# Rescheduling the down-projection weight loads, hidden-row maxima and one ternary clamp around the gated MLP phase

A Trainium2 kernel in raw Bass, reviewed for correctness before it was run.

## The reference

~~~python
import numpy as np
import jax
import jax.numpy as jnp
def _softmax(x, axis=-1):
    return jax.nn.softmax(x, axis=axis)
def _gelu(x):
    return jax.nn.gelu(x, approximate=True)
def _silu(x):
    return jax.nn.silu(x)
def _sigmoid(x):
    return jax.nn.sigmoid(x)
def _layernorm(x, axis=-1, eps=1e-05):
    m = jnp.mean(x, axis=axis, keepdims=True)
    v = jnp.var(x, axis=axis, keepdims=True)
    return (x - m) / jnp.sqrt(v + eps)
def _scatter_add(tgt, idx, src, axis=0):
    return tgt.at[idx].add(src)
def _segment_sum(src, seg, n):
    return jax.ops.segment_sum(src, seg, n)
kernel_name = 'mk_perceiver_d1_seqx_r2_6412f3'
def setup_inputs(seed: int=0):
    np.random.seed(seed)
    _w = jnp.asarray
    def _rec_inputs():
        import jax
        import jax.numpy as jnp
        _rk = jax.random.key(seed)
        x = 7.22e-05 + 1 * jax.random.normal(jax.random.fold_in(_rk, 1), (1, 512, 1024), jnp.float32)
        _lenS = 512 - jax.random.randint(jax.random.fold_in(_rk, 7), (1,), 0, max(1, 512 // 4) + 1, jnp.int32)
        _lenS2 = 8192 - jax.random.randint(jax.random.fold_in(_rk, 8), (1,), 0, max(1, 8192 // 4) + 1, jnp.int32)
        _ctx_512P = jax.random.normal(jax.random.fold_in(_rk, 11), (1, 16, 256), jnp.float32)
        _ctx_512c = jax.random.dirichlet(jax.random.fold_in(_rk, 511), 0.3 * jnp.ones((16,), jnp.float32), (1, 8192))
        _ctx_512t = jnp.einsum('bsk,bkd->bsd', _ctx_512c, _ctx_512P)
        _ctx_512t = _ctx_512t * jax.lax.rsqrt(jnp.mean(jnp.square(_ctx_512t)) + 1e-12) * 0.953939
        ctx_512 = -0.000514642 + 1.00011 * (_ctx_512t + 0.3 * jax.random.normal(jax.random.fold_in(_rk, 611), (1, 8192, 256), jnp.float32))
        return (x, ctx_512)
    x, ctx_512 = _rec_inputs()
    def _L0_xattn_setup():
        import jax, jax.numpy as jnp
        import numpy as np
        B, S, H, NH, L = (2, 1024, 1024, 16, 256)
        HD = H // NH
        key = jax.random.key(seed)
        k1, k2, k3, k4, k5 = jax.random.split(key, 5)
        scale = 0.02
        return {'q': jax.random.normal(k1, (B, S, H), dtype=jnp.float32), 'latent_kv': jax.random.normal(k2, (B, S, L), dtype=jnp.float32), 'Wq': jax.random.normal(k3, (H, H), dtype=jnp.float32) * scale, 'Wkv_expand': jax.random.normal(k4, (2 * H, L), dtype=jnp.float32) * scale, 'Wout': jax.random.normal(k5, (H, H), dtype=jnp.float32) * scale}
    _L0_xattn_all = _L0_xattn_setup()
    _L0_xattn_in = {k: v for k, v in _L0_xattn_all.items() if k in ('Wq', 'Wkv_expand', 'Wout')}
    del _L0_xattn_all
    def _L0_attn_setup():
        import jax, jax.numpy as jnp
        import numpy as np
        EPS_NORM = 1e-08
        EPS_Q = 1e-05
        def rms_norm(x, w):
            var = jnp.mean(x * x, axis=-1, keepdims=True)
            return x * jax.lax.rsqrt(var + EPS_NORM) * w
        def activation_quant(x):
            scale = 127.0 / jnp.clip(jnp.max(jnp.abs(x), axis=-1, keepdims=True), EPS_Q, None)
            return jnp.clip(jnp.round(x * scale), -128, 127) / scale
        def weight_quant(w):
            scale = 1.0 / jnp.clip(jnp.mean(jnp.abs(w)), EPS_Q, None)
            return jnp.clip(jnp.round(w * scale), -1, 1) / scale
        def bitlinear(x, w, norm_w):
            xn = rms_norm(x, norm_w)
            xq = xn + jax.lax.stop_gradient(activation_quant(xn) - xn)
            wq = w + jax.lax.stop_gradient(weight_quant(w) - w)
            return jnp.einsum('bsh,oh->bso', xq, wq)
        key = jax.random.key(seed)
        k1, k2, k3 = jax.random.split(key, 3)
        H, I = (1024, 2816)
        x = jax.random.normal(k1, (4, 1024, H), dtype=jnp.float32)
        w_gate = jax.random.normal(k2, (2 * I, H), dtype=jnp.float32) * (1.0 / np.sqrt(H))
        w_down = jax.random.normal(k3, (H, I), dtype=jnp.float32) * (1.0 / np.sqrt(I))
        norm_gate = jnp.ones((H,), dtype=jnp.float32)
        norm_down = jnp.ones((I,), dtype=jnp.float32)
        return {'x': x, 'w_gate': w_gate, 'norm_gate': norm_gate, 'w_down': w_down, 'norm_down': norm_down}
    _L0_attn_all = _L0_attn_setup()
    _L0_attn_in = {k: v for k, v in _L0_attn_all.items() if k in ('w_gate', 'norm_gate', 'w_down', 'norm_down')}
    del _L0_attn_all
    def _L0_ffn_setup():
        import jax, jax.numpy as jnp
        import numpy as np
        B, S, D = (4, 1024, 1024)
        E, F, K = (8, 512, 2)
        SF = 512
        EPS = 1e-06
        def _rmsnorm(x, w, eps=EPS):
            var = jnp.mean(x * x, axis=-1, keepdims=True)
            return x * jax.lax.rsqrt(var + eps) * w
        key = jax.random.key(seed)
        ks = jax.random.split(key, 9)
        g = lambda k, shape, scale: jax.random.normal(k, shape, jnp.float32) * scale
        return {'x': g(ks[0], (B, S, D), 1.0), 'rms_weight': jnp.ones((D,), jnp.float32), 'router_w': g(ks[1], (D, E), 0.02), 'w_gate': g(ks[2], (E, D, F), 0.02), 'w_up': g(ks[3], (E, D, F), 0.02), 'w_down': g(ks[4], (E, F, D), 0.02), 'sw_gate': g(ks[5], (D, SF), 0.02), 'sw_up': g(ks[6], (D, SF), 0.02), 'sw_down': g(ks[7], (SF, D), 0.02)}
    _L0_ffn_all = _L0_ffn_setup()
    _L0_ffn_in = {k: v for k, v in _L0_ffn_all.items() if k in ('rms_weight', 'router_w', 'w_gate', 'w_up', 'w_down', 'sw_gate', 'sw_up', 'sw_down')}
    del _L0_ffn_all
    return {'x': x, 'ctx_512': ctx_512, 'L0_xattn_Wq': _L0_xattn_in['Wq'], 'L0_xattn_Wkv_expand': _L0_xattn_in['Wkv_expand'], 'L0_xattn_Wout': _L0_xattn_in['Wout'], 'L0_attn_w_gate': _L0_attn_in['w_gate'], 'L0_attn_norm_gate': _L0_attn_in['norm_gate'], 'L0_attn_w_down': _L0_attn_in['w_down'], 'L0_attn_norm_down': _L0_attn_in['norm_down'], 'L0_ffn_rms_weight': _L0_ffn_in['rms_weight'], 'L0_ffn_router_w': _L0_ffn_in['router_w'], 'L0_ffn_w_gate': _L0_ffn_in['w_gate'], 'L0_ffn_w_up': _L0_ffn_in['w_up'], 'L0_ffn_w_down': _L0_ffn_in['w_down'], 'L0_ffn_sw_gate': _L0_ffn_in['sw_gate'], 'L0_ffn_sw_up': _L0_ffn_in['sw_up'], 'L0_ffn_sw_down': _L0_ffn_in['sw_down']}
def reference(x, ctx_512, L0_xattn_Wq, L0_xattn_Wkv_expand, L0_xattn_Wout, L0_attn_w_gate, L0_attn_norm_gate, L0_attn_w_down, L0_attn_norm_down, L0_ffn_rms_weight, L0_ffn_router_w, L0_ffn_w_gate, L0_ffn_w_up, L0_ffn_w_down, L0_ffn_sw_gate, L0_ffn_sw_up, L0_ffn_sw_down):
    import jax
    import jax.numpy as jnp
    def _L0_xattn_ref(q, latent_kv, Wq, Wkv_expand, Wout):
        import jax, jax.numpy as jnp
        import numpy as np
        B, S, H, NH, L = (2, 1024, 1024, 16, 256)
        HD = H // NH
        b, sq, _ = q.shape
        sk = latent_kv.shape[1]
        qp = q @ Wq.T
        kv = latent_kv @ Wkv_expand.T
        k, v = jnp.split(kv, 2, axis=-1)
        qh = qp.reshape(b, sq, NH, HD).transpose(0, 2, 1, 3)
        kh = k.reshape(b, sk, NH, HD).transpose(0, 2, 1, 3)
        vh = v.reshape(b, sk, NH, HD).transpose(0, 2, 1, 3)
        inv_sqrt_d = 1.0 / jnp.sqrt(jnp.float32(HD))
        scores = jnp.einsum('bhqd,bhkd->bhqk', qh, kh) * inv_sqrt_d
        causal = jnp.tril(jnp.ones((sq, sk), dtype=bool))
        scores = jnp.where(causal, scores, jnp.finfo(scores.dtype).min)
        attn = jax.nn.softmax(scores, axis=-1)
        out = jnp.einsum('bhqk,bhkd->bhqd', attn, vh)
        out = out.transpose(0, 2, 1, 3).reshape(b, sq, H)
        return out @ Wout.T
    def _L0_attn_ref(x, w_gate, norm_gate, w_down, norm_down):
        import jax, jax.numpy as jnp
        import numpy as np
        EPS_NORM = 1e-08
        EPS_Q = 1e-05
        def rms_norm(x, w):
            var = jnp.mean(x * x, axis=-1, keepdims=True)
            return x * jax.lax.rsqrt(var + EPS_NORM) * w
        def activation_quant(x):
            scale = 127.0 / jnp.clip(jnp.max(jnp.abs(x), axis=-1, keepdims=True), EPS_Q, None)
            return jnp.clip(jnp.round(x * scale), -128, 127) / scale
        def weight_quant(w):
            scale = 1.0 / jnp.clip(jnp.mean(jnp.abs(w)), EPS_Q, None)
            return jnp.clip(jnp.round(w * scale), -1, 1) / scale
        def bitlinear(x, w, norm_w):
            xn = rms_norm(x, norm_w)
            xq = xn + jax.lax.stop_gradient(activation_quant(xn) - xn)
            wq = w + jax.lax.stop_gradient(weight_quant(w) - w)
            return jnp.einsum('bsh,oh->bso', xq, wq)
        y = bitlinear(x, w_gate, norm_gate)
        gate, up = jnp.split(y, 2, axis=-1)
        h = gate * jax.nn.sigmoid(gate) * up
        return bitlinear(h, w_down, norm_down)
    def _L0_ffn_ref(x, rms_weight, router_w, w_gate, w_up, w_down, sw_gate, sw_up, sw_down):
        import jax, jax.numpy as jnp
        import numpy as np
        B, S, D = (4, 1024, 1024)
        E, F, K = (8, 512, 2)
        SF = 512
        EPS = 1e-06
        def _rmsnorm(x, w, eps=EPS):
            var = jnp.mean(x * x, axis=-1, keepdims=True)
            return x * jax.lax.rsqrt(var + eps) * w
        b, s, d = x.shape
        e = router_w.shape[1]
        h = _rmsnorm(x, rms_weight)
        ht = h.reshape(-1, d)
        t = ht.shape[0]
        logits = ht @ router_w
        probs = jax.nn.softmax(logits, axis=-1)
        topv, topi = jax.lax.top_k(probs, K)
        topv = topv / jnp.sum(topv, axis=-1, keepdims=True)
        w_dense = jnp.zeros((t, e), ht.dtype).at[jnp.arange(t)[:, None], topi].set(topv)
        g = jnp.einsum('td,edf->tef', ht, w_gate)
        u = jnp.einsum('td,edf->tef', ht, w_up)
        eo = jnp.einsum('tef,efd->ted', jax.nn.silu(g) * u, w_down)
        moe = jnp.einsum('te,ted->td', w_dense, eo)
        sh = jax.nn.silu(ht @ sw_gate) * (ht @ sw_up) @ sw_down
        return (moe + sh).reshape(b, s, d)
    x = x + _L0_xattn_ref(_layernorm(x, axis=-1), ctx_512, L0_xattn_Wq, L0_xattn_Wkv_expand, L0_xattn_Wout)
    x = x + _L0_attn_ref(_layernorm(x, axis=-1), L0_attn_w_gate, L0_attn_norm_gate, L0_attn_w_down, L0_attn_norm_down)
    x = x + _L0_ffn_ref(_layernorm(x, axis=-1), L0_ffn_rms_weight, L0_ffn_router_w, L0_ffn_w_gate, L0_ffn_w_up, L0_ffn_w_down, L0_ffn_sw_gate, L0_ffn_sw_up, L0_ffn_sw_down)
    return x
_drawn_inputs = setup_inputs
def setup_inputs(seed=0):
    import zlib
    import numpy as np
    out = dict(_drawn_inputs(seed))
    spreads = {'L0_attn_norm_gate': (1.0, 0.2),
     'L0_attn_norm_down': (1.0, 0.2),
     'L0_ffn_rms_weight': (1.0, 0.2)}
    factors = {}
    for name, (base, spread) in spreads.items():
        noise = np.random.default_rng([zlib.crc32(name.encode()), seed]).standard_normal(out[name].shape)
        drawn = base * np.exp(spread * noise) if base else spread * noise
        out[name] = jnp.asarray(drawn.astype(out[name].dtype))
    for name, factor in factors.items():
        out[name] = (out[name] * factor).astype(out[name].dtype)
    return out
~~~

## The kernel before

This version passed the check below.

Parts that the change does not touch are left out, as marked.

~~~python
from contextlib import ExitStack
import concourse.bass as bass
from concourse import mybir
P = 128
TOK, DM, LAT = 512, 1024, 256
NT = TOK // P
KD = DM // P
KL = LAT // P
NH, HD = 16, 64
NPAIR = NH // 2
FB, KB = 2816, 22
GC, GW = 11, 256
NE, FE, KE = 8, 512, 4
NGRP = NE + 1
RAW = 2048
NABS = 2 * GC + GC
NS = 3
R = 160
TAIL_R = R - P
MAXT = NS + NE + (2 * TOK - 1) // R
XT_TILES = MAXT + 2
HEAD = ((0, 0), (0, 1), (0, 2), (1, 0), (1, 1), (1, 2), (0, 3), (1, 3))
BLK0 = NS - 1
GATHER = (XT_TILES - BLK0) * R
DRAM_TILES = MAXT + NT + 2
NZERO = (XT_TILES - NS) * R // (P // 2)
TB = (0, 1)
TB_FIRST = (4, 5)
GBK = (0, 1, 3, 4)
AB = (2, 5)
HB3 = ((4, 5), (6, 1), (2, 3), (6, 1))
VB = ((6, 7, 0, 1), (2, 3, 4, 5))
WO_SLOTS = (4, 3, 0, 2)
WO_IN = (6, 8, 9, 8)
YB = ((6, 0), (1, 2), (4, 5), (3, 7))
ZB = (0, 1, 4, 3)
WQA = 6
WARM = 20
HGRP = ((0, 8), (8, 16), (16, 22))
WO_ORDER = (0, 1, 3, 2)
M_FIRST = (2, 3, 4, 5, 0, 1)
TAIL = ((9, 0), (9, 1), (10, 0), (10, 1), (9, 2), (9, 3), (10, 2), (10, 3))
DORD = (0, 2, 1, 3, 6, 7, 8, 9, 10)
RORD = (0, 2, 1, 3, 4, 5, 6, 7, 8, 9, 10)
HTB = ((4, 5, 4), (4, 5, 4), (4, 5, 6), (4, 5, 6))
HTW = ((None, None, 1), (3, None, 4), (6, 5, None), (7, 8, 9))
MAGIC = 12582912.0
RSQRT0 = 1597463007
HBLK = [(3, 0), (2, 512), (0, 896), (1, 1024)]
SOFF = dict(HBLK)
TBLK = [(0, 0), (1, 512), (3, 896), (2, 1024)]
TOFF = dict(TBLK)
STRIP = 1280
MBLK = ((384, 128, True), (768, 256, True), (1152, 128, True))
f32, f32r, bf16 = mybir.dt.float32, mybir.dt.float32r, mybir.dt.bfloat16
i16, i32, u32 = mybir.dt.int16, mybir.dt.int32, mybir.dt.uint32
ALU, ACT, AX = mybir.AluOpType, mybir.ActivationFunctionType, mybir.AxisListType
def program(nc, x, ctxT, wv, wqk, wo, wbit, n_gate, n_down, n_rms, wrt, wmoe, out, rows_dram):
    es = ExitStack()
    with es:
        sem_names = []
        def sem(name):
            sem_names.append(name)
            return es.enter_context(nc.semaphore(name))
# ... lines 65 to 77 left out
        XRES = keep("XRES", [P, NT, DM], f32)
        IDF = keep("IDF", [P, P], f32)
        IDB = keep("IDB", [P, P], bf16)
        MASK = keep("MASK", [P, 2 * P], bf16)
        TRI = keep("TRI", [P, P], bf16)
        ONEB = keep("ONEB", [P, P], bf16)
        ONEF = keep("ONEF", [P, P], f32)
        CST = keep("CST", [P, 4], f32)
        BN = keep("BN", [P, NT, 2, 6], f32)
        MV = keep("MV", [P, NT, 2], f32)
        SM = keep("SM", [P, 128], f32)
        ACCW = keep("ACCW", [P, NABS], f32)
        IOTA8 = keep("IOTA8", [P, 8], f32)
        CNT = keep("CNT", [1, 32], i32)
        SLOT = keep("SLOT", [P, 2, NT], i32)
        RT = keep("RT", [P, 512], f32)
        M0B = keep("M0B", [P, 2, NT, 8], bf16)
        MSB = keep("MSB", [P, NT, 8], bf16)
        I8 = keep("I8", [P, NT, 8], u32)
        BH = keep("BH", [P, NT, 7, 6], f32)
        MVH = keep("MVH", [P, NT, 2], f32)
        AMAX = keep("AMAX", [P, 7, NT], f32)
        SEED = keep("SEED", [P, 4], i32)
        NM = RT[:, 0:8].rearrange("p (a b) -> p a b", a=2)
        RS = RT[:, 8:16].rearrange("p (a b) -> p a b", a=2)
        RSI = RT[:, 16:24].rearrange("p (a b) -> p a b", a=2)
        WS = RT[:, 24:26]
        MC = RT[:, 26:28]
        SW = RT[:, 28:30]
        E1 = RT[:, 32:36].rearrange("p (a b) -> p a b", b=1)
        WT = RT[:, 36:48].rearrange("p (a b) -> p a b", b=NT)
        LG = RT[:, 64:96].rearrange("p (a b) -> p a b", b=8)
        M8 = RT[:, 96:128].rearrange("p (a b) -> p a b", b=8)
        I8F = RT[:, 128:160].rearrange("p (a b) -> p a b", b=8)
        CTF = RT[:, 160:192]
        NEF = RT[:, 192:200]
        AT = RT[:, 200:232].rearrange("p (a b) -> p a b", b=8)
        SLM = RT[:, 232:296].rearrange("p (k t e) -> p k t e", k=2, t=NT)
        SLF = RT[:, 296:304]
        POS = RT[:, 304:344]
        WR = keep("WR", [P, KD, 8], f32)
        start = keep.at
        a = Region(start)
        XTH = a("XTH", [P, KD, TOK], f32r)
        XTL = a("XTL", [P, KD, TOK], f32r)
        CTH = a("CTH", [P, KL, TOK], f32r)
        CTL = a("CTL", [P, KL, TOK], f32r)
        OTH = a("OTH", [P, KD, TOK], f32r)
        OTL = a("OTL", [P, KD, TOK], f32r)
        WQH = a("WQH", [P, KD + KL, P], f32r)
        WQL = a("WQL", [P, KD + KL, P], f32r)
        QH = a("QH", [P, TOK], f32r)
        QL = a("QL", [P, TOK], f32r)
        KH = a("KH", [P, TOK], f32r)
        KLo = a("KLo", [P, TOK], f32r)
        VH = a("VH", [P, NT, 3, HD], f32r)
        VL = a("VL", [P, NT, 3, HD], f32r)
        PTH = [a(f"PTH{h}", [P, STRIP], f32r) for h in range(2)]
        PTL = [a(f"PTL{h}", [P, STRIP], f32r) for h in range(2)]
        V = a("V", [P, NT, DM], f32)
        PR = [a(f"PR{h}", [P, STRIP], f32) for h in range(2)]
        RA = [a(f"RA{j}", [P, RAW], f32) for j in range(5)]
        CTX = nc.alloc_sbuf_tensor_at("CTX", [P, KL, TOK], f32, offset=V.manual_sbuf_range[0])
        WVH = nc.alloc_sbuf_tensor_at("WVH", [P, KL, DM], f32r, offset=OTH.manual_sbuf_range[0])
        WVL = nc.alloc_sbuf_tensor_at("WVL", [P, KL, DM], f32r, offset=OTL.manual_sbuf_range[0])
        XN = [nc.alloc_sbuf_tensor_at(f"XN{t}", [P, DM], f32, offset=T.manual_sbuf_range[0])
              for t, T in enumerate((PR[0], PR[1], QH, KH))]
        w = [Region(T.manual_sbuf_range[0]) for T in (XTH, XTL, V, CTH, WQH)]
        WOH = [w[m](f"WOH{m}", [P, 2, DM], f32r) for m in range(4)]
        WOL = [w[m + m // 3](f"WOL{m}", [P, 2, DM], f32r) for m in range(4)]
        last = Region(a.at)
        ZERO = last("ZERO", [P, DM // 2], f32)
        RX = [nc.alloc_sbuf_tensor_at(f"RX{j}", [P, RAW], f32, offset=T[0].manual_sbuf_range[0])
# ... lines 151 to 155 left out
        TX = [nc.alloc_sbuf_tensor_at(f"TX{c}", [P, KD, 2 * GW], bf16, offset=T.manual_sbuf_range[0])
# ... lines 157 to 161 left out
        HQ = b("HQ", [P, FB], bf16)
        b.at = start + 38912
        HB = b("HB", [P, NT, FB], f32)
        TG = [b(f"TG{s}", [P, KD, 2 * GW], bf16) for s in range(2)]
        z = Region(b.at)
        TD2 = b("TD2", [P, KB - 16, DM], bf16)
        HQT = [b(f"HQT{s}", [P, KB, P], bf16) for s in range(2)]
        ND = b("ND", [P, FB], f32)
        XQ = b("XQ", [P, KD, TOK], bf16)
        RD = b("RD", [P, RAW], f32)
        SG = [b(f"SG{t}", [P, GW], f32) for t in range(2)]
# ... lines 173 to 175 left out
        Z = [z(f"Z{s}", [P, DM], f32) for s in range(2)]
        ZQ = [z(f"ZQ{s}", [P, DM], bf16) for s in range(2)]
        NG = z("NG", [P, DM], f32)
        JUNK = at("JUNK", [P, RAW], bf16, 83968)
        RB = RA[1:]
        c = Region(start)
        WH, WL = [None] * 3, [None] * 3
        WH[1:] = [c(f"WH{m}", [P, RAW * 2], f32r) for m in (1, 2)]
        HTH = c("HTH", [P, KE, P], f32r)
        HTL = c("HTL", [P, KE, P], f32r)
        SI = c("SI", [P, FE], f32)
        XT = nc.alloc_sbuf_tensor_at("XT", [P, KD, TAIL_R], f32, offset=HTH.manual_sbuf_range[0] + 4 * KE * 2 * R)
# ... lines 188 to 190 left out
        EX = c("EX", [P, KD, 2, R], f32r)
        UT = c("UT", [P, 3, R], f32)
        HX = nc.alloc_sbuf_tensor_at("HX", [P, KE, 2 * R], f32r, offset=HTH.manual_sbuf_range[0])
# ... lines 194 to 198 left out
        RC = RB + [c(f"RC{j}", [P, RAW], f32) for j in (4, 5)]
        H3 = c("H3", [P, NT, DM], f32)
        assert c.at == RA[1].manual_sbuf_range[0]
        HE = Region(a.at)("HE", [P, FE], f32)
        SR = Region(a.at)("SR", [P, KE, R], f32)
        kept = Region(H3.manual_sbuf_range[0])
        HTKH = kept("HTKH", [P, KE, P], f32r)
        HTKL = kept("HTKL", [P, KE, P], f32r)
        YS = kept("YS", [P, DM], f32)
        XG = kept("XG", [P, DM], f32)
        XY = kept("XY", [P, DM], f32)
        XTAIL, YTAIL = slice(0, TAIL_R), slice(TAIL_R, 2 * TAIL_R)
        RB16 = [RB[j][:, :].bitcast(i16)[:, 0:RAW] for j in range(4)]
        RD2 = nc.alloc_sbuf_tensor_at("RD2", [P, RAW], f32, offset=HQT[0].manual_sbuf_range[0])
        RIN = {i: nc.alloc_sbuf_tensor_at(f"RIN{i}", [P, RAW], f32, offset=T.manual_sbuf_range[0] + at)
# ... lines 214 to 217 left out
        NR = r("NR", [P, DM], f32)
# ... lines 219 to 222 left out
        GA = g("GA", [P, NT, DM], f32)
        GB = g("GB", [P, NT, DM], f32)
        BK = [es.enter_context(nc.psum_tensor(f"BK{i}", [P, 1536 if i in (0, 3) else 512], f32))
              for i in (0, 3, 6, 7)]
        STR = BK[0:2]
        bank = [BK[i // 3][:, i % 3 * 512:i % 3 * 512 + 512] if i < 6 else BK[i - 4][:, :] for i in range(8)]
        S = {}
# ... lines 230 to 256 left out
        def three(e, dst, pairs, first, last):
            m, n = None, len(pairs)
            for i, (sh, sl, mh, ml) in enumerate(pairs):
                for j, (st, mv) in enumerate(((sh, mh), (sh, ml), (sl, mh))):
                    m = e.matmul(dst, st, mv, start=first and i == 0 and j == 0, stop=last and i == n - 1 and j == 2)
            return m
        def highs(e, dst, pairs, first=True):
            for i, (sh, mh, ml) in enumerate(pairs):
                e.matmul(dst, sh, mh, start=first and i == 0, stop=False)
                e.matmul(dst, sh, ml, start=False, stop=False)
        def lows(e, dst, pairs):
# ... lines 268 to 289 left out
        def group_of(e, gi):
            e_n = CNT[0:1, bass.ds(gi, 1)] if not isinstance(gi, int) else CNT[0:1, gi:gi + 1]
            e_t = CNT[0:1, bass.ds(gi + 10, 1)] if not isinstance(gi, int) else CNT[0:1, gi + 10:gi + 11]
            return e.value_load(e_n, min_val=1, max_val=NT), e.value_load(e_t, min_val=NS, max_val=MAXT - 1)
        def waits(e, *pairs):
# ... lines 295 to 331 left out
        def _(e):
# ... lines 333 to 340 left out
            def qk_load(c):
                e.wait_ge(free_a[0], c + 1)
                src = wqk[c] if isinstance(c, int) else wqk[bass.ds(c, 1), :, :].rearrange("a p n -> p (a n)")
                e.dma_start(RA[0][:, 0:STRIP], src).then_inc(in_a[0], 16)
            def sum_load(j, chunk, uses):
                if uses is not None:
                    e.wait_ge(free_a[j], uses)
                src = wbit[chunk] if isinstance(chunk, int) else \
                    wbit[bass.ds(chunk, 1), :, :].rearrange("a p n -> p (a n)")
                e.dma_start(RA[j][:, :], src).then_inc(in_a[j], 16)
            def wo_load(m):
# ... lines 352 to 389 left out
            def bit_load(j, chunk, name, uses):
                e.wait_ge(s(name), uses)
                e.dma_start(RB[j][:, :], wbit[chunk]).then_inc(in_b[j], 16)
            def down_load(i, name):
                e.dma_start(down_raw(i)[:, :], wbit[2 * GC + i]).then_inc(s(name) if isinstance(name, str) else name, 16)
            e.wait_ge(s("wo_d"), 2)
            for n in range(4):
                bit_load(n, 4 + n, "tern", 1 + n)
            down_load(1, "raw_d")
            e.wait_ge(s("y_tile"), NT)
            e.dma_start(ND[:, :], n_down.partition_broadcast(P)).then_inc(s("nd_in"), 16)
            for n in range(4):
                bit_load(n, 8 + n, "tern_a", 1 + n)
            down_load(0, in_x[0])
            e.wait_ge(s("zq"), NT)
            down_load(2, in_x[1])
            down_load(3, "raw_e")
            down_load(8, "raw_8")
            for n in range(4):
                bit_load(n, 12 + n, "tern", 5 + n)
            for n in range(4):
                bit_load(n, 16 + n, "tern", 9 + n)
            for n in range(2):
                bit_load(n, 20 + n, "tern", 13 + n)
            for n in range(2):
                bit_load(2 + n, 2 * GC + 6 + n, "tern", 15 + n)
            for n in range(2):
                bit_load(n, 2 * GC + 4 + n, "tern", 17 + n)
            e.wait_ge(s("ternd"), DORD.index(1) + 1)
            down_load(9, "raw_d")
            bit_load(0, 2 * GC + 10, "tern_a", 5)
            e.wait_ge(s("h"), 8 + 4 * GC)
            e.dma_start(NR[:, :], n_rms.partition_broadcast(P)).then_inc(s("nr_in"), 16)
            def group_loads(gi, first):
                for j in (1, 2, 3, 0, 4, 5) if first else range(6):
                    if first and j < 4:
                        e.wait_ge(*((s("tern_a"), 6) if j == 1 else (s("ternd"), DORD.index((10, None, 6, 7)[j]) + 1)))
                    elif first:
                        e.wait_ge(s("d_pe"), 2 * NT)
                    else:
                        e.wait_ge(free_c[j], gi)
                    e.dma_start(RC[j][:, :], wmoe[bass.ds(gi * 6 + j, 1), :, :].rearrange("a p n -> p (a n)"))\
                        .then_inc(in_c[j], 16)
            group_loads(0, True)
            group_loads(1, False)
            e.sem_inc(s("e_in"), 32 * NS)
# ... lines 436 to 439 left out
            row = e.snap((total - BLK0) * R)
            e.dma_start(rows_dram[bass.ds(row, P), :], H3[:, NS, :]).then_inc(s("x_in3"), 16)
            e.wait_ge(s("rows"), 1)
            e.wait_ge(s("et_pe"), 2 * NS)
# ... lines 444 to 451 left out
            def store(t):
                row, tail = e.snap((t - NS) * R), e.snap((t - NS) * R + P)
                waits(e, ("ys_a", t + 1), ("ys_d", t + 1), ("y_st", t * 32 + 32))
                e.dma_start(rows_dram[bass.ds(row, P), :], YS[:, :]).then_inc(s("y_st"), 16)
                e.dma_start(rows_dram[bass.ds(tail, TAIL_R), :], XY[YTAIL, :]).then_inc(s("y_st"), 16)
            def tile(t):
                row, tail = e.snap((t - NS + 3) * R), e.snap((t - NS + 3) * R + P)
                store(t)
                e.wait_ge(s("et_pe"), t * 2 + 4)
                e.dma_start(XG[:, :], rows_dram[bass.ds(row, P), :]).then_inc(s("e_in"), 16)
                e.dma_start(XY[XTAIL, :], rows_dram[bass.ds(tail, TAIL_R), :]).then_inc(s("e_in"), 16)
            with e.Fori(1, NE) as gi:
                group_loads(gi + 1, False)
                n, t0 = group_of(e, gi)
                with e.Fori(0, n) as i:
                    tile(t0 + i)
            for j in range(6):
                e.wait_ge(free_c[j], NE + 1)
                e.dma_start(RC[j][:, :], wmoe[j]).then_inc(in_c[j], 16)
            n, t0 = group_of(e, NE)
            with e.Fori(0, n) as i:
                tile(t0 + i)
            store(total)
            waits(e, ("y_st", total * 32 + 64), ("e_in", total * 32 + 64))
# ... lines 476 to 485 left out
        def _(e):
# ... lines 487 to 502 left out
            def zero_rows(half):
                src = rows_dram[bass.ds(half * (P // 2) + R * (NS - BLK0), P // 2), :]
                e.dma_start(src.rearrange("a (u v) -> (a u) v", u=2), ZERO[:, :]).then_inc(s("zero"), 16)
            def w_split(c, second=False):
# ... lines 507 to 519 left out
            def v_lo(c):
                e.wait_ge(s("vp_hi"), c + 1)
                e.tensor_tensor(VL[:, :, 0:3:2, :], V[:, :, bass.ds(c * P, P)].rearrange("p t (a b) -> p t a b", a=2),
                                VH[:, :, 0:3:2, :].bitcast(f32), ALU.subtract)\
                    .then_inc(s("vp_lo"), 1)
# ... lines 525 to 528 left out
            for q, at in enumerate((slice(0, WQA * P), slice(WQA * P, STRIP))):
# ... lines 530 to 533 left out
                e.tensor_tensor(lo, RX[1][:, at], hi.bitcast(f32), ALU.subtract).then_inc((s("wq_a"), free_a[0])[q], 1)
            w_split(1, True)
            v_lo(0)
            with e.Fori(2, NPAIR) as c:
# ... lines 538 to 546 left out
            wo_lo(3)
            def norm_down(t, n, at, width):
                e.wait_ge(s("hst"), n + 1)
                cs = bass.ds(at, width)
                e.tensor_tensor(HB[:, t, cs], HB[:, t, cs], ND[:, cs], ALU.mult).then_inc(s("hnd"), 1)
            e.wait_ge(s("nd_in"), 16)
            for t in range(NT):
                norm_down(t, t, 0, 2 * GW)
            with e.Fori(1, 4) as it:
                for t in range(NT):
# ... lines 557 to 583 left out
        def _(e):
# ... lines 585 to 624 left out
            def absum_x(j, column):
                e.wait_ge(in_x[j], 16 + 16 * j)
                e.tensor_reduce(ACCW[:, column:column + 1], RX[j][:, :], AX.X, ALU.add, apply_absolute_value=True)\
                    .then_inc(sum_x[j], 1)
            def absum(j, column, n):
                e.wait_ge(in_a[j], n)
                e.tensor_reduce(ACCW[:, column], RA[j][:, :], AX.X, ALU.add, apply_absolute_value=True)\
                    .then_inc(free_a[j], 1)
            def k_split(c):
# ... lines 634 to 639 left out
            def row_maxima(c):
                for h in range(2):
                    for n, (i, off) in enumerate(HBLK):
                        if h == 0 and n != 2:
                            e.wait_ge(s("s_pe"), c * 3 + (1, 2, 0, 3)[n])
                        ins = e.tensor_reduce(NM[:, h, i:i + 1], STR[h][:, off:off + P * (i + 1)], AX.X, ALU.max,
                                              negate=True)
                        if n != 1:
                            ins.then_inc(s("nmax"), 1)
# ... lines 649 to 662 left out
            def out_lo(c):
                at = bass.ds(c, 1)
                e.wait_ge(s("ot_hi"), c + 1)
                e.tensor_tensor(OTL[:, at, :].rearrange("p a n -> p (a n)"), bank[7],
# ... lines 667 to 672 left out
            def pair(c, more):
# ... lines 674 to 678 left out
                if more:
                    absum(2, bass.ds(c * 3 + 10, 1), c * 16 + 16)
                else:
                    wo_lo(0)
# ... lines 683 to 688 left out
            with e.Fori(1, NPAIR - 1) as c:
                pair(c, True)
            pair(NPAIR - 1, False)
            row_maxima(NPAIR - 1)
# ... lines 693 to 697 left out
            def weight_scales():
                e.wait_ge(s("wsum_pe"), 1)
                o(e.tensor_scalar(MC[:, 0:1], bank[7][:, 0:1], 1.0 / (2 * FB * DM), 1e-5, ALU.mult, ALU.max))
                o(e.tensor_scalar(MC[:, 1:2], bank[7][:, 1:2], 1.0 / (FB * DM), 1e-5, ALU.mult, ALU.max))
                e.reciprocal(SW[:, :], MC[:, :]).then_inc(s("wscale"), 1)
            def gate_rows(t):
# ... lines 704 to 714 left out
                o(e.scalar_tensor_tensor(out=zt[:, :], in0=XRES[:, t, :], scalar=col(1)[:, one], in1=NG[:, :],
                                         op0=ALU.add, op1=ALU.mult))
                o(e.tensor_reduce(col(6)[:, one], zt[:, :], AX.X, ALU.max, apply_absolute_value=True))
                inv_sqrt(e, col(2)[:, one], col(3)[:, one], col(5)[:, one], veps[0])
                o(e.tensor_scalar(col(7)[:, one], col(6)[:, one], col(5)[:, one], 1e-5, ALU.mult, ALU.max))
                o(e.reciprocal(col(8)[:, one], col(7)[:, one]))
                o(e.tensor_scalar(col(8)[:, one], col(8)[:, one], col(5)[:, one], 127.0, ALU.mult, ALU.mult))
                if t >= 2:
                    e.wait_ge(s("zt_pe"), t - 1)
                o(e.tensor_scalar(ZQ[t % 2][:, :].bitcast(i16), zt[:, :], col(8)[:, one], None, ALU.mult))
                e.tensor_copy(ZQ[t % 2][:, :], ZQ[t % 2][:, :].bitcast(i16)).then_inc(s("zq"), 1)
            def gate_scale(ts):
                e.tensor_scalar(col(9)[:, ts], col(7)[:, ts], MC[:, 0:1], 1.0 / 127.0, ALU.mult, ALU.mult)\
# ... lines 728 to 730 left out
            for j, n in ((1, NPAIR + 1), (2, NPAIR), (3, NPAIR), (4, 6)):
                e.wait_ge(free_a[j], n)
            e.tensor_reduce(WS[:, 0:1], ACCW[:, 0:2 * GC], AX.X, ALU.add)
            e.tensor_reduce(WS[:, 1:2], ACCW[:, 2 * GC:NABS], AX.X, ALU.add).then_inc(s("wsum"), 1)
            e.wait_ge(s("norm_in"), 32)
            weight_scales()
            gate_rows(0)
            def ternary(dst, j, n):
                e.wait_ge(s("rnd"), n + 1)
                e.tensor_scalar(dst, RB16[j], 1.0, -1.0, ALU.min, ALU.max).then_inc(s("tern"), 1)
            def gate_weights(c):
                dst = gate_buffer(c)
                for q in range(2):
                    ternary(dst[:, 4 * q:4 * q + 4, :].rearrange("p a b -> p (a b)"), 2 * (c % 2) + q, 2 * c + q)
            def down_rows(i):
                T, k = (TD2, 2 * i - 16) if isinstance(i, int) and i >= 8 else (TD1, 2 * i)
                return T[:, bass.ds(k, 2), :].rearrange("p a b -> p (a b)")
            def down_clamp(i):
                raw = down_raw(i)[:, :].bitcast(i16)[:, 0:RAW]
                e.wait_ge(s("rnd_d"), RORD.index(i) + 1)
                e.tensor_scalar(down_rows(i), raw, 1.0, -1.0, ALU.min, ALU.max).then_inc(s("ternd"), 1)
            def hidden_block(c, t, n, bank_, gate=None):
                at = bass.ds(c * GW, GW)
                e.wait_ge(s("silu"), n + 1)
                e.scalar_tensor_tensor(out=HB[:, t, at], in0=bank_[:, GW:2 * GW],
                                       scalar=col(9)[:, t:t + 1], in1=SG[t if gate is None else gate][:, :],
                                       op0=ALU.mult, op1=ALU.mult).then_inc(s("h"), 1)
            def block_stats(u, t, n, at, width):
                waits(e, ("h", n + 9))
                e.bn_stats(BH[:, t, bass.ds(u, 1), :].rearrange("p a b -> p (a b)"), HB[:, t, bass.ds(at, width)])\
                    .then_inc(s("hst"), 1)
            def unit_max(u, at, width):
                waits(e, ("hnd", u * 4 + 4))
                e.tensor_reduce(AMAX[:, bass.ds(u, 1), :].rearrange("p a b -> p (a b)"),
                                HB[:, :, bass.ds(at, width)], AX.X, ALU.max, apply_absolute_value=True)\
                    .then_inc(s("hmx"), 1)
            def group(c):
                for t in range(NT):
                    hidden_block(c, t, 4 * c + t, bank[4 * (c % 2) + t])
                    if c % 2:
                        block_stats(c // 2, t, 4 * c + t, (c - 1) * GW, 2 * GW)
            def pair_max(u):
                unit_max(u, u * (2 * GW), 2 * GW)
            gate_weights(0)
            gate_rows(1)
            gate_weights(1)
            gate_rows(2)
            gate_scale(slice(0, 3))
            gate_rows(3)
            gate_scale(slice(3, 4))
            for n, (c, t) in enumerate(HEAD):
                hidden_block(c, t, n, bank[4 * c + t])
                if c:
                    block_stats(0, t, n, 0, 2 * GW)
            gate_weights(4)
            group(2)
            gate_weights(5)
            pair_max(0)
            group(3)
            gate_weights(6)
            group(4)
            gate_weights(7)
            pair_max(1)
            group(5)
            gate_weights(8)
            down_clamp(0)
            group(6)
            gate_weights(9)
            pair_max(2)
            group(7)
            gate_weights(10)
            down_clamp(2)
            for t in range(NT):
                hidden_block(8, t, 32 + t, bank[t])
                block_stats(4, t, 32 + t, 8 * GW, GW)
                if t == 1:
                    pair_max(3)
            down_clamp(1)
            def last_block(n):
                c, t = TAIL[n]
                hidden_block(c, t, 36 + n, bank[4 * (10 - c) + t], tail_gate(c, t))
                block_stats(c - 4, t, 36 + n, c * GW, GW)
            def last_maximum(n):
                c, t = TAIL[n]
                e.wait_ge(s("hnd"), 20 + n + 1)
                e.tensor_reduce(AMAX[:, c - 4, t:t + 1], HB[:, t, c * GW:c * GW + GW], AX.X, ALU.max,
                                apply_absolute_value=True).then_inc(s("hmx"), 1)
            def hidden_root(t0, n):
                two = slice(t0, t0 + n)
                e.wait_ge(s("hst"), 20 + 2 * (t0 + n))
                for t in range(t0, t0 + n):
                    ins = e.bn_aggr(MVH[:, t, :], BH[:, t, :, :].rearrange("p a b -> p (a b)"))
                o(ins)
                mean, var = (MVH[:, two, k:k + 1].rearrange("p a b -> p (a b)") for k in range(2))
                x, y, a, b = col(4)[:, two], col(12)[:, two], col(3)[:, two], col(16)[:, two]
                o(e.tensor_tensor(x, mean, mean, ALU.mult))
                o(e.scalar_tensor_tensor(out=x, in0=var, scalar=1e-8, in1=x, op0=ALU.add, op1=ALU.add))
                o(e.tensor_scalar(SEED[:, two], x.bitcast(i32), 1, None, ALU.logical_shift_right))
                o(e.tensor_scalar(y.bitcast(i32), SEED[:, two], -1.0, float(RSQRT0), ALU.mult, ALU.add))
                for _ in range(3):
                    o(e.tensor_tensor(a, y, y, ALU.mult))
                    o(e.scalar_tensor_tensor(out=b, in0=a, scalar=-0.5, in1=x, op0=ALU.mult, op1=ALU.mult))
                    o(e.scalar_tensor_tensor(out=y, in0=b, scalar=1.5, in1=y, op0=ALU.add, op1=ALU.mult))
            def hidden_scale(t0, n):
                two = slice(t0, t0 + n)
                y = col(12)[:, two]
                e.wait_ge(s("hmx"), 5 + 2 * (t0 + n))
                for t in range(t0, t0 + n):
                    ins = e.tensor_reduce(col(11)[:, t:t + 1], AMAX[:, :, t:t + 1].rearrange("p a b -> p (a b)"), AX.X,
                                          ALU.max)
                o(ins)
                o(e.tensor_tensor(col(13)[:, two], col(11)[:, two], y, ALU.mult))
                o(e.tensor_scalar(col(13)[:, two], col(13)[:, two], 1e-5, None, ALU.max))
                o(e.reciprocal(col(6)[:, two], col(13)[:, two]))
                e.tensor_scalar(col(8)[:, two], col(13)[:, two], MC[:, 1:2], 1.0 / 127.0, ALU.mult, ALU.mult)
                o(e.scalar_tensor_tensor(out=col(6)[:, two], in0=col(6)[:, two], scalar=127.0, in1=y, op0=ALU.mult,
                                         op1=ALU.mult))
            def hidden_integers(t):
                if t:
                    e.wait_ge(s("ht_pe"), 3 * t)
                for k0, k1 in HGRP if t == 0 else ((0, KB),):
                    at = slice(k0 * P, k1 * P)
                    o(e.tensor_scalar(HQ[:, at].bitcast(i16), HB[:, t, at], col(6)[:, t:t + 1], None, ALU.mult))
                    e.tensor_copy(HQ[:, at], HQ[:, at].bitcast(i16)).then_inc(s("hq"), 1)
            def second_residual(t):
                for q in range(2):
                    v = XRES[:, t, q * 512:q * 512 + 512]
                    e.wait_ge(s("d_pe"), 2 * t + q + 1)
                    ins = e.scalar_tensor_tensor(out=v, in0=bank[2 * (t % 2) + q], scalar=col(8)[:, t:t + 1], in1=v,
                                                 op0=ALU.mult, op1=ALU.add)
                ins.then_inc(s("x3"), 1)
            def split(gi, m, qs=(0, 1)):
                for q in qs:
                    j = 2 * m + q
                    e.wait_ge(s("m_hi"), gi * 6 + (M_FIRST[j] if isinstance(gi, int) and gi == 1 else j) + 1)
                    e.tensor_tensor(WL[m][:, q * RAW:q * RAW + RAW], RC[j][:, :],
                                    WH[m][:, q * RAW:q * RAW + RAW].bitcast(f32), ALU.subtract)\
# ... lines 868 to 914 left out
            def hidden_product(t):
                waits(e, ("gate_a", t * 3 + 3), ("up_pe", t * 4 + 4))
                for q in range(2):
                    cs = slice(q * 256, q * 256 + 256)
                    e.tensor_tensor(HE[:, cs], bank[1][:, cs], SI[:, cs], ALU.mult).then_inc(s("eh"), 1)
                if isinstance(t, int) and t == 0:
                    e.wait_ge(s("pos_pe"), 1)
                    e.tensor_copy(POS[:, :], bank[7][:, 64:104]).then_inc(s("pos_rd"), 1)
# ... lines 923 to 949 left out
                e.tensor_copy(H3T[t][:, 4:8, :], r3(bank[HB3[t][1]], 4)).then_inc(s("h3t_d"), 1)
            def router_rows(t):
                one = slice(t, t + 1)
                tile_stats(e, t, 1e-6)
                e.sem_inc(s("v_eps"), 1)
                veps[0] += 1
                o(e.scalar_tensor_tensor(out=H3[:, t, :], in0=XRES[:, t, :], scalar=col(1)[:, one], in1=NR[:, :],
                                         op0=ALU.add, op1=ALU.mult))
                inv_sqrt(e, col(2)[:, one], col(3)[:, one], col(5)[:, one], veps[0])
                e.sem_inc(s("ln"), 1)
            last_block(0)
            last_block(1)
            unit_max(4, 8 * GW, GW)
            down_clamp(3)
            last_block(2)
            last_maximum(0)
            last_maximum(1)
            last_block(3)
            hidden_root(0, 2)
            last_maximum(2)
            last_maximum(3)
            hidden_scale(0, 2)
            hidden_integers(0)
            hidden_integers(1)
            for n in range(4, 8):
                last_block(n)
            down_clamp(6)
            down_clamp(7)
            hidden_root(2, 2)
            for n in range(4, 8):
                last_maximum(n)
            hidden_scale(2, 2)
            down_clamp(8)
            down_clamp(9)
            down_clamp(10)
            hidden_integers(2)
            second_residual(0)
            hidden_integers(3)
            e.wait_ge(s("x3"), 1)
# ... lines 989 to 1011 left out
            for t in range(NT):
                ins = e.max(M8[:, t, :], LG[:, t, :])
            o(ins)
            for t in range(NT):
# ... lines 1016 to 1045 left out
            o(ins)
            o(e.tensor_reduce(SLF[:, :], SLM[:, :, :, :].rearrange("p k t e -> p (k t) e"), AX.X, ALU.add))
            e.tensor_scalar(SLOT[:, :, :].rearrange("p a b -> p (a b)"), SLF[:, :], float(-BLK0 * R), None, ALU.add)\
                .then_inc(s("slots"), 1)
# ... lines 1050 to 1080 left out
            with e.Fori(1, NE) as gi:
                n, t0 = group_of(e, gi)
                with e.Fori(0, n) as i:
                    tile(t0 + i)
                split_all(gi + 1)
            n, t0 = group_of(e, NE)
            with e.Fori(0, n) as i:
                tile(t0 + i)
            total = e.value_load(CNT[0:1, 31:32], min_val=NS + NE, max_val=MAXT)
            split(NE + 1, 0)
# ... lines 1091 to 1119 left out
        def _(e):
# ... lines 1121 to 1308 left out
            def gate_block(c, t):
                n = 4 * c + t
                waits(e, ("g_pe", n + 2), ("h", n + 5))
                e.activation(SG[t][:, :], bank[4 * (c % 2) + t][:, 0:GW], ACT.Silu, scale=col(9)[:, t:t + 1])\
                    .then_inc(s("silu"), 1)
            def group(c):
                j, use = 2 * ((c + 3) % 2), (c + 3) // 2
                gate_block(c, 0)
# ... lines 1317 to 1346 left out
            def hidden_t(t):
                for q, (k0, k1) in enumerate(HGRP):
                    e.wait_ge(s("ht_pe"), 3 * t + q + 1)
                    e.activation(HQT[t % 2][:, k0:k1, :], r3(bank[HTB[t][q]].bitcast(bf16)[:, 0:P * (k1 - k0)], k1 - k0),
                                 ACT.Copy).then_inc(s("hqt"), 1)
            def split(gi, t0, ms=(0, 1, 2), qs=(0, 1)):
                for m in ms:
                    if t0 is not None:
                        e.wait_ge(s(("gate_pe", "up_pe", "y2_pe")[m]), t0 + 1 if m == 2 else t0 * (2, 4)[m])
                    for q in qs:
                        e.wait_ge(in_c[2 * m + q], gi * 16 + 16)
# ... lines 1358 to 1468 left out
        def _(e):
# ... lines 1470 to 1476 left out
            def values_rest(q):
                cs = slice(q * 512, q * 512 + 512)
                for t in range(NT):
                    three(e, bank[VB[q][t]], [(CTH[:, 1, t * P:t * P + P], CTL[:, 1, t * P:t * P + P],
                                               WVH[:, 1, cs], WVL[:, 1, cs])], False, True).then_inc(s("v_pe"), 1)
            def x_rows(t):
                e.wait_ge(s("xn_a" if t == 1 else "xn"), (1, 1, 2, 3)[t])
# ... lines 1484 to 1508 left out
            def project_first(c):
                e.wait_ge(s("wq_a"), c + 1)
                if isinstance(c, int) and c == 0:
                    three(e, bank[7], part(range(KL), CTH, CTL, 4), True, True).then_inc(s("k_pe"), 1)
                    e.wait_ge(s("xt_lo"), 2 * NT - 1)
                m = three(e, bank[6], part(range(4), XTH, XTL, 0), True, False)
# ... lines 1515 to 1517 left out
                e.wait_ge(s("ot_lo"), c)
                three(e, bank[7], part(range(KL), CTH, CTL, 4), True, True).then_inc(s("k_pe"), 1)
            def project_rest(c):
                e.wait_ge(free_a[0], c + 2)
                three(e, bank[6], part(range(4, KD), XTH, XTL, KL), False, True).then_inc(s("q_pe"), 1)
            def scores(c):
                for h in range(2):
# ... lines 1525 to 1579 left out
            def rows_t(t):
                e.wait_ge(s("zq"), t + 1)
                for k in range(KD):
                    m = e.transpose(bank[ZB[t]].bitcast(bf16)[:, k * P:k * P + P], ZQ[t % 2][:, k * P:k * P + P],
# ... lines 1584 to 1599 left out
            wout(0, 0, (7,), False, True)
            wout(0, 1, (7,), False, True).then_inc(s("y_tile"), 1)
            e.wait_ge(s("wsum"), 1)
            e.matmul(bank[7][:, 0:2], ONEF[:, :], WS[:, :], start=True, stop=True).then_inc(s("wsum_pe"), 1)
            for t in range(1, NT):
                wout(t, 0, range(KD), True, True)
                if t == 3:
                    e.wait_ge(s("wscale"), 1)
                wout(t, 1, range(KD), True, True).then_inc(s("y_tile"), 1)
                rows_t(t - 1)
            def gate_block(weights, out, t):
# ... lines 1611 to 1639 left out
            def hidden_t(t):
                e.wait_ge(s("hq"), t + 3 if t else 1)
                for q, (k0, k1) in enumerate(HGRP):
# ... lines 1643 to 1651 left out
                    m.then_inc(s("ht_pe"), 1)
            def down_part(t, q, k0, k1):
                for k in range(k0, k1):
                    m = e.matmul(bank[2 * (t % 2) + q], HQT[t % 2][:, k, :],
# ... lines 1656 to 1866 left out
def kernel(**inputs):
# ... lines 1868 to 1904 left out
    args = [nc.dram_tensor(n, v.shape, mybir.dt.from_np(v.dtype), kind="ExternalInput").ap()
            for n, v in arrays.items()]
    out = nc.dram_tensor("out", (TOK, DM), f32, kind="ExternalOutput").ap()
    rows = nc.dram_tensor("rows", (DRAM_TILES * R, DM), f32, kind="Internal").ap()
# ... lines 1909 to 1912 left out
~~~

## The change

The change shortens the Vector engine's path between the last gate blocks and the first down-projection rows. Each pair maximum is taken after the following group, when its normalised columns should already be waiting. The maxima of units 3 and 4 are split by token halves, so that rows 0 and 1 get their scale sooner. The clamp of down chunk 3 moves between the integer conversions of row 0, and two raw down loads are reordered around the gate chunk loads so that each arrives nearer its use.

~~~diff
--- before.py
+++ after.py
@@ -400,16 +400,16 @@
             e.dma_start(ND[:, :], n_down.partition_broadcast(P)).then_inc(s("nd_in"), 16)
             for n in range(4):
                 bit_load(n, 8 + n, "tern_a", 1 + n)
             down_load(0, in_x[0])
-            e.wait_ge(s("zq"), NT)
             down_load(2, in_x[1])
-            down_load(3, "raw_e")
-            down_load(8, "raw_8")
             for n in range(4):
                 bit_load(n, 12 + n, "tern", 5 + n)
+            e.wait_ge(s("zq"), NT)
+            down_load(3, "raw_e")
             for n in range(4):
                 bit_load(n, 16 + n, "tern", 9 + n)
+            down_load(8, "raw_8")
             for n in range(2):
                 bit_load(n, 20 + n, "tern", 13 + n)
             for n in range(2):
                 bit_load(2 + n, 2 * GC + 6 + n, "tern", 15 + n)
@@ -758,20 +758,20 @@
             def block_stats(u, t, n, at, width):
                 waits(e, ("h", n + 9))
                 e.bn_stats(BH[:, t, bass.ds(u, 1), :].rearrange("p a b -> p (a b)"), HB[:, t, bass.ds(at, width)])\
                     .then_inc(s("hst"), 1)
-            def unit_max(u, at, width):
-                waits(e, ("hnd", u * 4 + 4))
-                e.tensor_reduce(AMAX[:, bass.ds(u, 1), :].rearrange("p a b -> p (a b)"),
-                                HB[:, :, bass.ds(at, width)], AX.X, ALU.max, apply_absolute_value=True)\
+            def unit_max(u, at, width, t0=0, t1=NT):
+                waits(e, ("hnd", u * 4 + t1))
+                e.tensor_reduce(AMAX[:, bass.ds(u, 1), t0:t1].rearrange("p a b -> p (a b)"),
+                                HB[:, t0:t1, bass.ds(at, width)], AX.X, ALU.max, apply_absolute_value=True)\
                     .then_inc(s("hmx"), 1)
             def group(c):
                 for t in range(NT):
                     hidden_block(c, t, 4 * c + t, bank[4 * (c % 2) + t])
                     if c % 2:
                         block_stats(c // 2, t, 4 * c + t, (c - 1) * GW, 2 * GW)
-            def pair_max(u):
-                unit_max(u, u * (2 * GW), 2 * GW)
+            def pair_max(u, t0=0, t1=NT):
+                unit_max(u, u * (2 * GW), 2 * GW, t0, t1)
             gate_weights(0)
             gate_rows(1)
             gate_weights(1)
             gate_rows(2)
@@ -784,29 +784,28 @@
                     block_stats(0, t, n, 0, 2 * GW)
             gate_weights(4)
             group(2)
             gate_weights(5)
+            group(3)
             pair_max(0)
-            group(3)
             gate_weights(6)
             group(4)
             gate_weights(7)
+            group(5)
             pair_max(1)
-            group(5)
             gate_weights(8)
             down_clamp(0)
             group(6)
             gate_weights(9)
+            group(7)
             pair_max(2)
-            group(7)
             gate_weights(10)
             down_clamp(2)
             for t in range(NT):
                 hidden_block(8, t, 32 + t, bank[t])
                 block_stats(4, t, 32 + t, 8 * GW, GW)
-                if t == 1:
-                    pair_max(3)
             down_clamp(1)
+            pair_max(3, 0, 2)
             def last_block(n):
                 c, t = TAIL[n]
                 hidden_block(c, t, 36 + n, bank[4 * (10 - c) + t], tail_gate(c, t))
                 block_stats(c - 4, t, 36 + n, c * GW, GW)
@@ -833,9 +832,9 @@
                     o(e.scalar_tensor_tensor(out=y, in0=b, scalar=1.5, in1=y, op0=ALU.add, op1=ALU.mult))
             def hidden_scale(t0, n):
                 two = slice(t0, t0 + n)
                 y = col(12)[:, two]
-                e.wait_ge(s("hmx"), 5 + 2 * (t0 + n))
+                e.wait_ge(s("hmx"), 9 + 3 * t0)
                 for t in range(t0, t0 + n):
                     ins = e.tensor_reduce(col(11)[:, t:t + 1], AMAX[:, :, t:t + 1].rearrange("p a b -> p (a b)"), AX.X,
                                           ALU.max)
                 o(ins)
@@ -851,8 +850,10 @@
                 for k0, k1 in HGRP if t == 0 else ((0, KB),):
                     at = slice(k0 * P, k1 * P)
                     o(e.tensor_scalar(HQ[:, at].bitcast(i16), HB[:, t, at], col(6)[:, t:t + 1], None, ALU.mult))
                     e.tensor_copy(HQ[:, at], HQ[:, at].bitcast(i16)).then_inc(s("hq"), 1)
+                    if t == 0 and k1 == 16:
+                        down_clamp(3)
             def second_residual(t):
                 for q in range(2):
                     v = XRES[:, t, q * 512:q * 512 + 512]
                     e.wait_ge(s("d_pe"), 2 * t + q + 1)
@@ -958,10 +959,9 @@
                 inv_sqrt(e, col(2)[:, one], col(3)[:, one], col(5)[:, one], veps[0])
                 e.sem_inc(s("ln"), 1)
             last_block(0)
             last_block(1)
-            unit_max(4, 8 * GW, GW)
-            down_clamp(3)
+            unit_max(4, 8 * GW, GW, 0, 2)
             last_block(2)
             last_maximum(0)
             last_maximum(1)
             last_block(3)
@@ -972,8 +972,10 @@
             hidden_integers(0)
             hidden_integers(1)
             for n in range(4, 8):
                 last_block(n)
+            pair_max(3, 2, 4)
+            unit_max(4, 8 * GW, GW, 2, 4)
             down_clamp(6)
             down_clamp(7)
             hidden_root(2, 2)
             for n in range(4, 8):
~~~

## The check

The check is the build for the chip, then a run in the instruction-level simulator with its race detector on. The run must end, and the outputs must be finite and agree with the reference within bounds. The ways it can end:

A. it passes
B. a data race: two accesses to the same memory (SBUF, PSUM or DRAM) that nothing orders, a PSUM bank conflict among them
C. a semaphore race: a wait that different increments can meet, or an increment or clear that is not ordered with a wait and can change what the wait sees
D. deadlock or hang: instructions wait on each other for ever, whether the build finds the cycle, the simulator stops, or the run times out
E. NaN or inf turns up in an output or on the way
F. wrong values: finite, but they differ from the reference by more than the check allows
G. a read of memory that was never written or still holds another tile's data, or an access out of bounds
H. the build refuses the kernel: no space, an operand or instruction that the hardware rules do not allow, or a check of the builder such as low-precision accumulation
I. the chip stops the program with an error

## The review, before the run

**Maxima counts.** `hmx` now rises by 3 for pairs 0 to 2, then 1 for `pair_max(3, 0, 2)`, 1 for `unit_max(4, ..., 0, 2)` and 4 for tail maxima 0 to 3. That makes 9, and `hidden_scale(0, 2)` waits for `9 + 3 * 0`. Then come 2 more halves and 4 tail maxima, giving 15, which equals `9 + 3 * 2`. Safe.

**Coverage of AMAX.** Rows 0 and 1 have units 0 to 6 before the first scale, and rows 2 and 3 have them before the second. No column is read unwritten.

**`hnd` waits.** `u * 4 + t1` gives 14, 16, 18 and 20. The Pool engine multiplies in the order t = 0..3 within a unit, so 14 covers rows 0 and 1 of unit 3. HB is not rewritten afterwards. Safe.

**Shapes.** `AMAX[:, bass.ds(u, 1), t0:t1]` is [P,1,2] with outer stride 4. Merging works only if the size-1 dimension is ignored. The existing `MVH[:, two, k:k+1]` merge relies on the same kind of leniency. Small build risk.

**`ternd` order.** It remains 0, 2, 1, 3, 6, 7, 8, 9, 10, which matches DORD, so the indexed waits keep their meaning.

**Queue deadlock.** Load 3 now sits behind `tern` 8, and load 8 behind `tern` 12. Rounding follows RORD. Clamp 0 comes only after gate chunk 8, so rounding 3 should fall well after gate 5. Rounding 8 follows chunks 4 and 5, which load later still. A cycle looks unlikely.

**Load 2 before `zq`.** Its destination is not shown. If it overlaps NG or Z, it races with `gate_rows(3)`. `y_tile` and `tern_a` precede it now, `zq` no longer does. The wait is kept directly before load 3, which suggests that 3 is the chunk whose buffer lies over the z region.

**Raw buffer of chunk 3 (least trusted).** Offsets from `start`:
- HB ends at 38912 + 45056 = 83968.
- The two TG buffers end at 100352, where z begins.
- TD2 ends at 112640, where HQT[0] begins.
- NG occupies 112640 to 116736.
- `RD2` is placed at `HQT[0].manual_sbuf_range[0]`, so it spans 112640 to 120832 and covers NG and all of HQT[0].

Which chunk can use RD2?
- Chunk 1 loads before `y_tile`, while WOH2 still holds 118784 onward. It shares `raw_d` with 9, so RD fits it.
- Chunk 0 never waited for `zq`.
- Chunk 8 is clamped after HQT[0] has been filled for row 0.
- Chunks 4 to 7 and 10 arrive in RB.

That leaves 2 or 3. The name `raw_e` beside `raw_d`, and the `zq` wait kept before 3, point to 3.

If so, the old order was protected. `down_clamp(3)` preceded `hidden_integers(0)`, and the chain `hq` 1 → `ht_pe` 1 → ScalarE's HQT[0] write put the clamp's read first. Now `if t == 0 and k1 == 16: down_clamp(3)` runs after `hq` has already been raised for columns 0:8 and 8:16.

TensorE starts on `e.wait_ge(s("hq"), 1 ...)`. ScalarE's `hidden_t(0)` waits only for `ht_pe` before writing `HQT[0][:, 0:8, :]`, bytes 112640 to 114688. The clamp reads the int16 half of the raw buffer, 112640 to 116736. These overlap, and no shown wait makes ScalarE follow `ternd` 4. The Trainium skill's architecture page says engines are ordered only through semaphores, so program order on VectorE does not help.

If RD2 instead belongs to chunk 2, its load now precedes `zq` and may overwrite NG during its last read. Either assignment opens an SBUF overlap. Only a hidden wait, or a different use of RD2, would close it.

**Numerics.** Unchanged, apart from the effects of such an overlap.

Chances: A 0.27, B 0.60, C 0.02, D 0.04, E 0.01, F 0.03, G 0.01, H 0.02, I 0.00.

Forecast: B

## The result

The version failed with a data race.

~~~text
RaceCondition: Single-core race (core 0)
WRITE(HQT0_125) without proper synchronization with prior op READ(RD2_165) which is DVE instruction #439, but this WRITE is only synchronized with DVE instructions through #436.
Prior Instruction I-1598 : DVE TensorScalarPtr wait:S[rnd_d]>=4 out=[dt.bfloat16@TD1_117_set+6144:[[16384, 128], [1, 2048]]] in=[dt.int16@RD2_165_set:[[4096, 128], [1, 2048]], 1, -1] op0=AluOpType.min reverse0=False op1=AluOpType.max reverse1=False apply_transpose=False is_tensor_scalar_addr=False is_scalar_tensor_tensor=False is_tensor_tensor_scan=False negate_second_output=False  update:S[ternd]++1
Current Instruction I-2919 : ACT Activation wait:S[ht_pe]>=1 out=[dt.bfloat16@HQT0_125_set:[[2816, 128], [1, 1024]]] in=[dt.bfloat16@BK3_set+1024:[[3072, 128], [1, 1024]], 0, 1, 0] func=ActivationFunctionType.Copy  update:S[hqt]++1
~~~

## The repair

A later version passed the same check. Against the failing version:

~~~diff
--- before.py
+++ after.py
@@ -34,19 +34,19 @@
 WO_IN = (6, 8, 9, 8)
 YB = ((6, 0), (1, 2), (4, 5), (3, 7))
 ZB = (0, 1, 4, 3)
 WQA = 6
 WARM = 20
 HGRP = ((0, 8), (8, 16), (16, 22))
 WO_ORDER = (0, 1, 3, 2)
 M_FIRST = (2, 3, 4, 5, 0, 1)
 TAIL = ((9, 0), (9, 1), (10, 0), (10, 1), (9, 2), (9, 3), (10, 2), (10, 3))
-DORD = (0, 2, 1, 3, 6, 7, 8, 9, 10)
+DORD = (0, 2, 3, 1, 6, 7, 8, 9, 10)
 RORD = (0, 2, 1, 3, 4, 5, 6, 7, 8, 9, 10)
 HTB = ((4, 5, 4), (4, 5, 4), (4, 5, 6), (4, 5, 6))
 HTW = ((None, None, 1), (3, None, 4), (6, 5, None), (7, 8, 9))
 MAGIC = 12582912.0
 RSQRT0 = 1597463007
 HBLK = [(3, 0), (2, 512), (0, 896), (1, 1024)]
 SOFF = dict(HBLK)
 TBLK = [(0, 0), (1, 512), (3, 896), (2, 1024)]
 TOFF = dict(TBLK)
@@ -797,20 +797,20 @@
             group(6)
             gate_weights(9)
             group(7)
             pair_max(2)
             gate_weights(10)
             down_clamp(2)
             for t in range(NT):
                 hidden_block(8, t, 32 + t, bank[t])
                 block_stats(4, t, 32 + t, 8 * GW, GW)
-            down_clamp(1)
             pair_max(3, 0, 2)
+            down_clamp(3)
             def last_block(n):
                 c, t = TAIL[n]
                 hidden_block(c, t, 36 + n, bank[4 * (10 - c) + t], tail_gate(c, t))
                 block_stats(c - 4, t, 36 + n, c * GW, GW)
             def last_maximum(n):
                 c, t = TAIL[n]
                 e.wait_ge(s("hnd"), 20 + n + 1)
                 e.tensor_reduce(AMAX[:, c - 4, t:t + 1], HB[:, t, c * GW:c * GW + GW], AX.X, ALU.max,
                                 apply_absolute_value=True).then_inc(s("hmx"), 1)
@@ -846,19 +846,19 @@
                                          op1=ALU.mult))
             def hidden_integers(t):
                 if t:
                     e.wait_ge(s("ht_pe"), 3 * t)
                 for k0, k1 in HGRP if t == 0 else ((0, KB),):
                     at = slice(k0 * P, k1 * P)
                     o(e.tensor_scalar(HQ[:, at].bitcast(i16), HB[:, t, at], col(6)[:, t:t + 1], None, ALU.mult))
                     e.tensor_copy(HQ[:, at], HQ[:, at].bitcast(i16)).then_inc(s("hq"), 1)
                     if t == 0 and k1 == 16:
-                        down_clamp(3)
+                        down_clamp(1)
             def second_residual(t):
                 for q in range(2):
                     v = XRES[:, t, q * 512:q * 512 + 512]
                     e.wait_ge(s("d_pe"), 2 * t + q + 1)
                     ins = e.scalar_tensor_tensor(out=v, in0=bank[2 * (t % 2) + q], scalar=col(8)[:, t:t + 1], in1=v,
                                                  op0=ALU.mult, op1=ALU.add)
                 ins.then_inc(s("x3"), 1)
             def split(gi, m, qs=(0, 1)):
                 for q in qs:
~~~

## Which parts matter

Each of these was run through the same check:

- only the part of the repair at lines 43 to 43 (from `DORD = (0, 2, 1, 3, 6, 7, 8, 9, 10)`) of the failing version: failed with a data race, as before
- only the part of the repair at lines 806 to 808 (from `down_clamp(1)`) of the failing version: failed with a data race, as before
- only the part of the repair at lines 855 to 855 (from `down_clamp(3)`) of the failing version: failed with a data race ("RaceCondition: Single-core race (core 0) / READ(RD_129) without proper synchronization with prior op WRITE(RD_129) that updates raw_d to 32, but this READ only waited on raw_d >= 16. The prior op is SDMA packets on HWDGE queue of SP (qSPDynamicHW) engines 0,1,2,3,4,5,6,7,8,9,10,11,12,13,14,15 (#83 on engine 0). / Prior Instruction I-352 :  SP DMACopy wait:S[ternd]>=3 out=[dt.float32@RD_129_set:[[2048, 128], [1, 2048]]] in=[dt.float32@wbit_set+8126464:[[2048, 128], [1, 2048]]] queue=qSPDynamicHW mode=Copy oob_is_err=True cce_op=AluOpType.bypass single_pac")
- the repair without its part at lines 43 to 43 (from `DORD = (0, 2, 1, 3, 6, 7, 8, 9, 10)`) of the failing version: failed with a data race ("RaceCondition: Single-core race (core 0) / READ(RD_129) without proper synchronization with prior op WRITE(RD_129) that updates raw_d to 32, but this READ only waited on raw_d >= 16. The prior op is SDMA packets on HWDGE queue of SP (qSPDynamicHW) engines 0,1,2,3,4,5,6,7,8,9,10,11,12,13,14,15 (#83 on engine 0). / Prior Instruction I-352 :  SP DMACopy wait:S[ternd]>=3 out=[dt.float32@RD_129_set:[[2048, 128], [1, 2048]]] in=[dt.float32@wbit_set+8126464:[[2048, 128], [1, 2048]]] queue=qSPDynamicHW mode=Copy oob_is_err=True cce_op=AluOpType.bypass single_pac")
- the repair without its part at lines 806 to 808 (from `down_clamp(1)`) of the failing version: read memory that it had not written, or went out of bounds ("RuntimeError: Attempt to read data for sbuf tensor TD1_117 (id: 74) accessed memory that's potentially conflicting with /   - RIN2_167 (line 213, ")
- the repair without its part at lines 855 to 855 (from `down_clamp(3)`) of the failing version: failed with a data race, as before

## Why

**The shared memory.** `RD2` is placed at `HQT[0].manual_sbuf_range[0]`, so both buffers start on the same byte. Each is addressed here relative to that start.

The first failure names the reader as the ternary clamp of down chunk 3. Its output is `TD1_117_set+6144`, row 6 of TD1, which is `2 * i` for i = 3. Its wait `rnd_d>=4` is `RORD.index(3) + 1`. It reads 2048 int16 values, bytes 0 to 4096 of `RD2`.

The writer is ScalarE's copy in `hidden_t(0)` for columns 0:8. It writes 1024 bf16 values, bytes 0 to 2048 of `HQT0`. That is the first half of what the clamp reads.

**The order that was lost.** The writer waits for `ht_pe>=1`. TensorE raises `ht_pe` after `e.wait_ge(s("hq"), t + 3 if t else 1)`, which is `hq` 1 for row 0. VectorE raises `hq` to 1 in the first pass over `HGRP`, with the copy of columns 0:8.

Before the change, `down_clamp(3)` stood ahead of `hidden_integers(0)`, so any wait on `hq` 1 also covered it. The change puts it under `if t == 0 and k1 == 16:`, after the copy of columns 8:16.

Counting back from the clamp, #439, gives copy 8:16 as #438, its scaling as #437 and copy 0:8 as #436. This takes `o(...)` to emit one instruction; its body is left out. The message's "only synchronized with DVE instructions through #436" is then exactly `hq` 1. Nothing makes ScalarE wait for the clamp.

The writes of columns 8:16 cover bytes 2048 to 4096. If they wait only on `hq` 2, they are open in the same way. The message reports the first pair only.

**The repair.** It swaps the two clamps. Chunk 3 is clamped after `pair_max(3, 0, 2)`, long before `hq` 1, and chunk 1 takes the place inside the conversion. Chunk 1's raw data lies in `RD`, which no run reports as clashing with HQT[0].

The clamp order becomes 0, 2, 3, 1, so `DORD` changes with it. The load of chunk 9 into `RD` waits on `DORD.index(1) + 1`, which goes from 3 to 4.

**What the part runs show.** All three parts are needed.
- Only `DORD`, or only lines 806 to 808: the clamp of chunk 3 still runs inside the conversion, and the race stays. Leaving out line 855 does the same.
- Without `DORD`, load 9 is let go at `ternd>=3`, which clamp 3 now supplies, before clamp 1 has read `RD`. The message shows this: `wbit_set+8126464` is 31 chunks of 262144 elements, and 31 is `2 * GC + 9`. Line 855 alone meets the same message, since chunk 1 is then clamped a second time after load 9 has been released.
- Without lines 806 to 808, chunk 3 is never clamped, and TD1 is read while it may still hold `RIN2` bytes.

This cures the fault: the read is once more ahead of the `hq` increment that releases the write.

The rest of the change is not involved. The halved and delayed maxima, the new `hmx` counts and the moved loads, `down_load(2, in_x[1])` ahead of the `zq` wait among them, all remain in the version that passed.

Returning `down_clamp(3)` to its old place, with the old `DORD`, is a plausible smaller repair; not run with the rest of the change. The printed text of the RD race does not name its reading instruction. Whether the order of `pair_max(3, 0, 2)` and the clamp matters was not tested.

## On a chip

Very likely yes: ScalarE could overwrite raw chunk 3 before VectorE has clamped it, leaving wrong down weights in TD1 and finite wrong outputs, depending on timing. This rests on the code's shared start address and on the Trainium skill's architecture page, which says engines run in parallel and are ordered only by semaphores; no chip run is shown.

## The review in hindsight

The review forecast B and named the fault. The deciding step was to compute the span of `RD2`, find by elimination, the name `raw_e` and the kept `zq` wait that chunk 3 was its likely user, and then follow "`hq` 1 → `ht_pe` 1 → ScalarE's HQT[0] write" to see that the moved clamp comes after the release. Its byte ranges agree with the tool's: a 4096-byte read against a 2048-byte write from the same start.

One branch turned out not to apply: "Either assignment opens an SBUF overlap." The second branch, chunk 2 in `RD2` overwriting NG, was a fallback. The message assigns `RD2` to chunk 3, and the version that passed keeps `down_load(2, in_x[1])` ahead of the `zq` wait. That does not weaken the forecast.

The review's check that `ternd` order still matched `DORD` was correct, and that coupling is what the repair then had to move.

## What to carry to other kernels

When an instruction is moved past a semaphore increment on its own engine, list the memory it reads or writes, aliases by address included, and ask which other engines that increment, directly or through further waits, lets read or write there. By itself, a wait on that increment covers nothing that comes after it in the signalling engine's order. When a counted semaphore stands for a fixed order of steps, changing the order means checking again every wait computed from it: here the repair without its new `DORD` released a load into a buffer that was still to be read.
